# A change to a kernel

A Trainium2 kernel in raw Bass. Each change is traced through the code before it is run; then its result is given, and at the end why.

## The inputs

From the reference program:

~~~python
kernel_name = 'mk_macaron_d1_jaxref_r8_d8ef2b'
_drawn_inputs = setup_inputs
def setup_inputs(seed: int=0):
    np.random.seed(seed)
    _w = jnp.asarray
    def _L0_attn_setup():
        import jax, jax.numpy as jnp
        import numpy as np
        D_MODEL = 128
        N_HEADS = 16
        D_HEAD = D_MODEL // N_HEADS
        BATCH = 2
        SEQ = 256
        key = jax.random.key(seed)
        ks = jax.random.split(key, 5)
        s = 1.0 / np.sqrt(D_MODEL)
        return {'x': jax.random.normal(ks[0], (BATCH, SEQ, D_MODEL), dtype=jnp.float32), 'W_qkv': jax.random.normal(ks[1], (3 * D_MODEL, D_MODEL), dtype=jnp.float32) * s, 'b_qkv': jax.random.normal(ks[2], (3 * D_MODEL,), dtype=jnp.float32) * 0.01, 'W_out': jax.random.normal(ks[3], (D_MODEL, D_MODEL), dtype=jnp.float32) * s, 'b_out': jax.random.normal(ks[4], (D_MODEL,), dtype=jnp.float32) * 0.01}
    _L0_attn_in = _L0_attn_setup()
    def _L0_ffn_setup():
        import jax, jax.numpy as jnp
        import numpy as np
        B, S, D = (2, 256, 128)
        H, E, P, K = (8, 8, 128, 2)
        SCALE = 1.0 / np.sqrt(P)
        def _get_sel_gate(x, w, route_scale):
            logits = jnp.einsum('bsd,ed->bse', x, w).astype(jnp.float32)
            raw = logits.reshape(x.shape[0], x.shape[1], H, E)
            probs = jax.nn.sigmoid(raw)
            vals, idx = jax.lax.top_k(probs, K)
            vals = vals / jnp.clip(vals.sum(-1, keepdims=True), 1e-09)
            vals = vals * route_scale
            gate = (jax.nn.one_hot(idx, E, dtype=vals.dtype) * vals[..., None]).sum(-2)
            return gate
        key = jax.random.key(seed)
        ks = jax.random.split(key, 8)
        std = 1.0 / np.sqrt(D)
        return {'x': jax.random.normal(ks[0], (B, S, D), jnp.float32), 'q_w': jax.random.normal(ks[1], (H * P, D), jnp.float32) * std, 'k_w': jax.random.normal(ks[2], (H * P, D), jnp.float32) * std, 'v_w': jax.random.normal(ks[3], (H * E, D, P), jnp.float32) * std, 'o_w': jax.random.normal(ks[4], (H * E, P, D), jnp.float32) * (1.0 / np.sqrt(H * P)), 'sel_v_w': jax.random.normal(ks[5], (H * E, D), jnp.float32) * std, 'sel_o_w': jax.random.normal(ks[6], (H * E, D), jnp.float32) * std, 'route_scale': jnp.ones((1,), jnp.float32)}
    _L0_ffn_in = _L0_ffn_setup()
    _d = {'L0_attn_x': _L0_attn_in['x'], 'L0_attn_W_qkv': _L0_attn_in['W_qkv'], 'L0_attn_b_qkv': _L0_attn_in['b_qkv'], 'L0_attn_W_out': _L0_attn_in['W_out'], 'L0_attn_b_out': _L0_attn_in['b_out'], 'L0_ffn_q_w': _L0_ffn_in['q_w'], 'L0_ffn_k_w': _L0_ffn_in['k_w'], 'L0_ffn_v_w': _L0_ffn_in['v_w'], 'L0_ffn_o_w': _L0_ffn_in['o_w'], 'L0_ffn_sel_v_w': _L0_ffn_in['sel_v_w'], 'L0_ffn_sel_o_w': _L0_ffn_in['sel_o_w'], 'L0_ffn_route_scale': _L0_ffn_in['route_scale']}
    _x0 = _d['L0_attn_x']
    _d['L0_attn_x'] = jax.random.normal(jax.random.fold_in(jax.random.key(seed), 1), (4, 512, 128), dtype=_x0.dtype)
    del _x0
    return _d
def setup_inputs(seed=0):
    import zlib
    import numpy as np
    out = dict(_drawn_inputs(seed))
    spreads = {}
    factors = {'L0_attn_b_qkv': 5.929, 'L0_attn_b_out': 5.428}
    for name, (base, spread) in spreads.items():
        noise = np.random.default_rng([zlib.crc32(name.encode()), seed]).standard_normal(out[name].shape)
        drawn = base * np.exp(spread * noise) if base else spread * noise
        out[name] = jnp.asarray(drawn.astype(out[name].dtype))
    for name, factor in factors.items():
        out[name] = (out[name] * factor).astype(out[name].dtype)
    return out
~~~

## The kernel

This version passes the check below. Parts that the changes do not touch are left out, as marked.

~~~python
from contextlib import ExitStack
import numpy as np
import concourse.bass as bass
from concourse import mybir
F32 = mybir.dt.float32
F32R = mybir.dt.float32r
ALU = mybir.AluOpType
ACT = mybir.ActivationFunctionType
AX = mybir.AxisListType
B, S, D = 4, 512, 128
P = 128
QT = S // P
H, E = 8, 8
HE = H * E
G = 4
NH, DH = 16, 8
NG, GH = 4, 4
R = 32
LN_EPS = 1e-5
FFN_SCALE = 1.0 / float(np.sqrt(P))
MHA_SCALE = 1.0 / float(np.sqrt(DH))
UNITS = H * QT
MU = NG * QT * GH
class Chain:
    def __init__(self, eng, sem):
        self.eng, self.sem, self.done, self.base = eng, sem, 0, 0
    def then(self, ins):
        ins.then_inc(self.sem, 1)
        self.done += 1
        return ins
    def settle(self):
        self.eng.wait_ge(self.sem, self.base + self.done)
    def link(self, ins):
        self.then(ins)
        self.settle()
    def enter(self, i, per):
        self.before, self.per = self.done + 0, per
        self.base, self.done = i * per + self.before, 0
    def leave(self, trips):
        assert self.done == self.per, (self.done, self.per)
        self.base, self.done = 0, self.before + trips * self.per
def macaron_kernel(nc, x, W_qkv, b_qkv, W_out, b_out, q_w, k_w, v_w, o_w, sel_v_w, sel_o_w, route_scale, out):
    ctx = ExitStack()
    with ctx:
        def sb(name, shape, dt=F32, at=ctx):
            return at.enter_context(nc.sbuf_tensor(name, shape, dt))
        def sem(name):
            return ctx.enter_context(nc.semaphore(name))
        xs = sb("xs", [P, B * QT, D])
        wv = sb("wv", [P, 2, HE, P], F32R)
        wo = sb("wo", [P, 2, HE, D], F32R)
# ... lines 52 to 66 left out
        xn = sb("xn", [P, QT, D])
        cnt = sb("cnt", [P, QT * 2 * H, E])
        cmp_ = sb("cmp", [P, QT * 2 * H, E])
        gsum = sb("gsum", [P, QT * 2 * H])
# ... lines 71 to 77 left out
        xhl = sb("xhl", [D, 2, S], F32R)
# ... lines 79 to 86 left out
            chl = sb("chl", [P, 2, S], F32R, base)
# ... lines 88 to 117 left out
        bank = [ctx.enter_context(nc.psum_tensor(f"bank{i}", [P, 512], F32)) for i in range(8)]
        gb = bank[0:4]
# ... lines 120 to 153 left out
        pt_act = sem("pt_act")
        pt_dve = sem("pt_dve")
        av_mm = sem("av_mm")
# ... lines 157 to 159 left out
        v0_mm = sem("v0_mm")
        v1_mm = sem("v1_mm")
        o0_mm = sem("o0_mm")
        o1_mm = sem("o1_mm")
        v_act = sem("v_act")
        v_dve = sem("v_dve")
        o_act = sem("o_act")
        o_dve = sem("o_dve")
        v_fold = sem("v_fold")
        o_acc = sem("o_acc")
        x_ffn = sem("x_ffn")
# ... lines 171 to 195 left out
        SMALL = 9 * 16
        block = ctx.enter_context(nc.Block())
        @block.sync
        def _(sp):
# ... lines 200 to 215 left out
            with sp.Fori(0, B) as b:
                sp.wait_ge(x_ffn, b + (B + 2))
                sp.dma_start(out_v[:, bass.ts(b, QT), :], xs[:, bass.ts(b, QT), :]).then_inc(stored, 16)
            sp.wait_ge(stored, 16 * B)
        @block.tensor
        def _(pe):
            mm, tr = nc.tensor.matmul, nc.tensor.transpose
            def split3(o, hi, lo, rhi, rlo):
                mm(o, hi, rhi, start=True, stop=False)
                mm(o, hi, rlo, start=False, stop=False)
                return mm(o, lo, rhi, start=False, stop=True)
            def prep_transpose(n, free):
                pe.wait_ge(xn_ready, n + 1)
                free()
                for k in range(QT):
                    last = tr(qc[:, k * P:(k + 1) * P], xn[:, k, :], ident[:])
                last.then_inc(xt_mm, 1)
            def prep_logits(n):
                pe.wait_ge(xt_ready, n + 1)
                for k in range(QT):
                    last = mm(qc[:, k * P:(k + 1) * P], xT[:, k * P:(k + 1) * P], selT[:], start=True, stop=True)
                last.then_inc(lg_mm, 1)
# ... lines 238 to 257 left out
            def ffn_stage(f, b):
                n = 4 * f + b
                t = 8 * f + b
                q, s_, u = 8 * n, UNITS * n, UNITS * n
                def query(h):
                    pe.wait_ge(c_lo, q + h - 1) if h >= 2 else None
                    split3(qc[:], mh[:, 0, h, :], mh[:, 1, h, :], xhl[:, 0, :], xhl[:, 1, :]).then_inc(q_mm, 1)
                def score(h, k):
                    i = QT * h + k
                    if k == 0:
                        pe.wait_ge(q_lo, q + h + 1)
                    if i >= 2:
                        pe.wait_ge(s_exp, s_ + i - 1)
                    c = slice(k * P, (k + 1) * P)
                    split3(sbk[i % 2][:], qhl[:, 0, c], qhl[:, 1, c], xhl[:, 0, :], xhl[:, 1, :]).then_inc(s_mm, 1)
                def values(h, k):
                    i = QT * h + k
                    c = slice(k * P, (k + 1) * P)
                    for half, (done, free) in enumerate(((v0_mm, v_act), (v1_mm, v_dve))):
                        if i >= 1:
                            pe.wait_ge(free, u + i)
                        e = slice(h * E + half * G, h * E + (half + 1) * G)
                        split3(gb[half][:], xhl[:, 0, c], xhl[:, 1, c], wv[:, 0, e, :], wv[:, 1, e, :]).then_inc(done, 1)
                def transposes(h, k):
                    i = QT * h + k
                    pe.wait_ge(s_exp, s_ + i + 1)
                    if i >= 1:
                        pe.wait_ge((pt_act, pt_dve)[(i - 1) % 2], 16 * n + (i - 1) // 2 + 1)
                    for c in range(QT):
                        last = tr(tb[:, c * P:(c + 1) * P], pp[:, i % 2, c * P:(c + 1) * P], ident[:])
                    last.then_inc(t_mm, 1)
                def context(h):
                    pe.wait_ge(pt_act, 16 * n + 2 * h + 2)
                    pe.wait_ge(pt_dve, 16 * n + 2 * h + 2)
                    pe.wait_ge(v_fold, u + QT * (h + 1))
                    if h < H - 1:
                        pe.wait_ge(q_lo, q + h + 2)
                    for c in range(QT):
                        last = mm(qc[:], vv[:, h % 2, c, :], pt[:, c, :], start=(c == 0), stop=(c == QT - 1))
                    last.then_inc(av_mm, 1)
                def outputs(h, k):
                    i = QT * h + k
                    c = slice(k * P, (k + 1) * P)
                    if k == 0:
                        pe.wait_ge(c_lo, q + h + 1)
                    if i == 0:
                        pe.wait_ge(x_ffn, n + 1)
                    for half, (done, free) in enumerate(((o0_mm, o_act), (o1_mm, o_dve))):
                        if i >= 1:
                            pe.wait_ge(free, u + i)
                        e = slice(h * E + half * G, h * E + (half + 1) * G)
                        split3(gb[2 + half][:], chl[:, 0, c], chl[:, 1, c], wo[:, 0, e, :], wo[:, 1, e, :]).then_inc(done, 1)
                pe.wait_ge(prep_done, t + 1)
                if f == 1:
                    pe.wait_ge(x_mha, B + 1)
                query(0)
                for k in range(QT):
                    values(0, k)
                for h in range(H):
                    for k in range(QT):
                        score(h, k)
                        if h < H - 1:
                            if k == QT - 1:
                                query(h + 1)
                            values(h + 1, k)
                        if k >= 1:
                            transposes(h, k - 1)
                        if h >= 1:
                            outputs(h - 1, k)
                        if (h, k) == (3, 0):
                            prep_transpose(t + 1, lambda: pe.wait_ge(c_lo, q + 3))
                        if (h, k) == (3, 2):
                            prep_logits(t + 1)
                            pe.wait_ge(lg_exp, t + 2)
                    transposes(h, QT - 1)
                    context(h)
                for k in range(QT):
                    outputs(H - 1, k)
            def mha_stage(b):
                t = B + b
                m = MU * b
                def stack(g):
                    for c, w in enumerate((wqs, wks)):
                        n = 2 * g + c
                        if n >= 1:
                            pe.wait_ge(qkf_ready, 2 * NG * b + n)
                        mm(qc[:], w[:, g, :], xT[:], start=True, stop=True).then_inc(qk_mm, 1)
                def score(i):
                    g, k, j = i // (QT * GH), i // GH % QT, i % GH
                    if i % (QT * GH) == 0:
                        pe.wait_ge(qk_ready, 2 * NG * b + 2 * g + 2)
                    if i >= GH:
                        pe.wait_ge(m_exp, m + i - GH + 1)
                    r = slice(R * j, R * j + R)
                    mm(bank[j][:], qk[r, g % 2, 0, k * P:(k + 1) * P], qk[r, g % 2, 1, :],
                       start=True, stop=True).then_inc(ms_mm, 1)
                def transposes(i):
                    pe.wait_ge(m_exp, m + i + 1)
                    if i >= 2:
                        pe.wait_ge((mpt_act, mpt_dve)[i % 2], MU // 2 * b + i // 2)
                    for c in range(QT):
                        last = tr(sbk[i % 2][:, c * P:(c + 1) * P], pm[:, i % GH, c * P:(c + 1) * P], ident[:])
                    last.then_inc(mt_mm, 1)
                def context(g, k):
                    a = QT * g + k
                    pe.wait_ge(mpt_act, MU // 2 * b + GH // 2 * (a + 1))
                    pe.wait_ge(mpt_dve, MU // 2 * b + GH // 2 * (a + 1))
                    if k == 0 and g == 0:
                        pe.wait_ge(vext_ready, b + 1)
                    if k == 0 and g >= 1:
                        pe.wait_ge(ot_ready, NG * b + g)
                    for c in range(QT):
                        for j in range(GH):
                            last = mm(tb[R * j:R * j + R, k * P:(k + 1) * P], vext[:, c, GH * g + j, :],
                                      ptm[:, j, c, :], start=(c == 0), stop=(c == QT - 1), skip_group_check=True)
                    last.then_inc(mav_mm, 1)
                def out_transposes(g):
                    pe.wait_ge(ot_ready, NG * b + g + 1)
                    if g < NG - 1:
                        pe.wait_ge(qkf_ready, 2 * NG * b + 2 * min(g + 2, NG))
                    for k in range(QT):
                        last = tr(qc[:, k * P:(k + 1) * P], oT[:, k * P:(k + 1) * P], ident[:])
                    last.then_inc(ott_mm, 1)
                pe.wait_ge(xt_ready, t + 1)
                pe.wait_ge(lg_exp, t + 1)
                pe.wait_ge(prep_done, t + 1)
                pe.wait_ge(x_ffn, B + 1)
                pe.wait_ge(x_mha, b + 1)
                for k in range(QT):
# ... lines 387 to 390 left out
                LEAD = 3
# ... lines 392 to 431 left out
        def _(act):
            activation = nc.scalar.activation
            def prep(n):
                act.wait_ge(xt_mm, n + 1)
                activation(xT[:], qc[:], ACT.Copy).then_inc(xt_ready, 1)
            def prep_exp(n):
                act.wait_ge(lg_mm, n + 1)
                activation(xn[:].rearrange("p t d -> p (t d)"), qc[:], ACT.Exp, scale=-1.0).then_inc(lg_exp, 1)
            act.wait_ge(mh_mm, 1)
            for h in range(2):
# ... lines 442 to 451 left out
            def ffn_stage(f, b):
                n = 4 * f + b
                t = 8 * f + b
                q, u = 8 * n, UNITS * n
                def query(h):
                    act.wait_ge(q_mm, q + h + 1)
                    activation(qhl[:, 0, :], qc[:], ACT.Copy).then_inc(q_hi, 1)
                def context(h):
                    act.wait_ge(av_mm, q + h + 1)
                    activation(chl[:, 0, :], qc[:], ACT.Copy).then_inc(c_hi, 1)
                def values(h, k):
                    i = QT * h + k
                    act.wait_ge(v0_mm, u + i + 1)
                    if i >= 2:
                        act.wait_ge(v_fold, u + i - 1)
                    for e in range(G):
                        last = activation(vt[:, i % 2, e * P:(e + 1) * P], gb[0][:, e * P:(e + 1) * P], ACT.Copy,
                                          scale=gate[:, k, h * E + e:h * E + e + 1])
                    last.then_inc(v_act, 1)
                def softmax(h, k):
                    i = QT * h + k
                    act.wait_ge(s_min, u + i + 1)
                    if i >= 2:
                        act.wait_ge(t_mm, u + i - 1)
                    activation(pp[:, i % 2, :], sbk[i % 2][:], ACT.Exp, bias=nmin[:, h % 2, k:k + 1], scale=-1.0,
                               accum_out=den[:, h % 2, k:k + 1]).then_inc(s_exp, 1)
                def copy_pt(h, k):
                    i = QT * h + k
                    act.wait_ge(t_mm, u + i + 1)
                    if k == 0 and h >= 1:
                        act.wait_ge(av_mm, q + h)
                    activation(pt[:, :, k * P:(k + 1) * P], tb[:].rearrange("p (c q) -> p c q", c=QT),
                               ACT.Copy).then_inc(pt_act, 1)
                def outputs(h, k):
                    i = QT * h + k
                    act.wait_ge(o0_mm, u + i + 1)
                    if k == 0:
                        act.wait_ge(gn_ready, q + h + 1)
                    if h >= 1 and i - QT >= 2:
                        act.wait_ge(o_acc, (UNITS - QT) * n + i - QT - 1)
                    o = acc[:, k, :] if h == 0 else ot[:, i % 2, :]
                    for e in range(G):
                        last = activation(o[:, e * D:(e + 1) * D], gb[2][:, e * D:(e + 1) * D], ACT.Copy,
                                          scale=gn[:, h % 2, k, e:e + 1])
                    last.then_inc(o_act, 1)
                act.wait_ge(prep_done, t + 1)
                act.wait_ge(x_ffn, n + 1)
                if f == 1:
                    act.wait_ge(x_mha, B + 1)
                query(0)
                for k in range(QT):
                    values(0, k)
                for h in range(H):
                    for k in range(QT):
                        softmax(h, k)
                        if h < H - 1:
                            if k == QT - 1:
                                query(h + 1)
                            values(h + 1, k)
                        if k % 2 == 1:
                            copy_pt(h, k - 1)
                        if h >= 1:
                            outputs(h - 1, k)
                        if (h, k) == (3, 0):
                            prep(t + 1)
                        if (h, k) == (3, 2):
                            prep_exp(t + 1)
                    context(h)
                for k in range(QT):
                    outputs(H - 1, k)
            def mha_stage(b):
                t = B + b
                m = MU * b
                def stack(g):
                    for c in range(2):
                        n = 2 * g + c
                        act.wait_ge(qk_mm, 2 * NG * b + n + 1)
                        if n >= 2:
                            act.wait_ge(qk_ready, 2 * NG * b + n - 1)
                        activation(qkf[:, c, :], qc[:], ACT.Identity,
                                   bias=bst[:, c * NG + g:c * NG + g + 1]).then_inc(qkf_ready, 1)
                def softmax(i):
                    act.wait_ge(m_max, m + i + 1)
                    if i >= GH:
                        act.wait_ge(mt_mm, m + i - GH + 1)
                    activation(pm[:, i % GH, :], bank[i % GH][:], ACT.Exp,
                               bias=mmax[:, i % GH:i % GH + 1], scale=-1.0).then_inc(m_exp, 1)
                def copy_pt(i):
                    act.wait_ge(mt_mm, m + i + 1)
                    if i >= GH:
                        act.wait_ge(mav_mm, QT * NG * b + i // GH)
                    activation(ptm[:, i % GH, :, :].rearrange("p c q -> p (c q)"), sbk[i % 2][:],
                               ACT.Copy).then_inc(mpt_act, 1)
                def copy_out(g):
                    act.wait_ge(mav_mm, QT * NG * b + QT * (g + 1))
                    if g >= 1:
                        act.wait_ge(ott_mm, NG * b + g)
                    activation(oT[:], tb[:], ACT.Copy).then_inc(ot_ready, 1)
                act.wait_ge(x_ffn, B + 1)
                act.wait_ge(x_mha, b + 1)
                stack(0)
                for i in range(MU):
                    g, u = i // (QT * GH), i % (QT * GH)
                    softmax(i)
                    if i % 2 == 1:
                        copy_pt(i - 1)
                    if g >= 1 and u == 1:
                        copy_out(g - 1)
                    if g < NG - 1 and u == 7:
                        stack(g + 1)
                    if g == NG - 1 and u == 7:
                        prep(t + 1)
                    if g == NG - 1 and u == 10:
                        prep_exp(t + 1)
                copy_out(NG - 1)
                act.wait_ge(ont_mm, b + 1)
                activation(oT[:], sbk[0][:], ACT.Copy).then_inc(ont_ready, 1)
# ... lines 569 to 572 left out
            with act.Fori(0, B) as b:
                ffn_stage(1, b)
        @block.vector
        def _(dve):
            v = nc.vector
            own = Chain(dve, dve_own)
            PREP = 12 + 3 * (E - 1)
            FFN_OWN = PREP + H
            MHA_OWN = PREP + 3 * NG
            def normalise(n, nb):
                for k in range(QT):
                    last = v.bn_stats(st[:, k, :], xs[:, nb * QT + k, :])
                own.link(last)
                v.memset(tick[:], 0.0)
                for k in range(QT):
                    last = v.bn_aggr(mv[:, k, :], st[:, k, :])
                last.then_inc(mv_ready, 1)
                dve.wait_ge(rstd_ready, n + 1)
                for k in range(QT):
                    last = v.tensor_scalar(xn[:, k, :], xs[:, nb * QT + k, :], mv[:, k, 0:1], rstd[:, k:k + 1],
                                           ALU.subtract, ALU.mult)
                last.then_inc(xn_ready, 1)
            def gates(n):
                pr = xn[:].rearrange("p t (g e) -> p (t g) e", e=E)
                dve.wait_ge(lg_exp, n + 1)
                own.link(v.memset(cnt[:], 0.0))
                own.link(v.tensor_scalar_add(pr, pr, 1.0))
                own.link(v.reciprocal(pr, pr))
                for k in range(1, E):
                    own.link(v.tensor_tensor(cmp_[:, :, 0:E - k], pr[:, :, 0:E - k], pr[:, :, k:E], ALU.is_ge))
                    own.link(v.tensor_tensor(cnt[:, :, k:E], cnt[:, :, k:E], cmp_[:, :, 0:E - k], ALU.add))
                    own.link(v.tensor_tensor(cnt[:, :, 0:E - k], cnt[:, :, 0:E - k], cmp_[:, :, 0:E - k], ALU.subtract))
                M = QT * 2 * H
                own.link(v.tensor_tensor(cmp_[:], cnt[:], thr[:].unsqueeze(1).to_broadcast([P, M, E]), ALU.is_lt))
                own.link(v.tensor_tensor(pr, pr, cmp_[:], ALU.mult))
                own.link(v.tensor_reduce(gsum[:], pr, AX.X, ALU.add))
                own.link(v.tensor_scalar_max(gsum[:], gsum[:], 1e-9))
                own.link(v.reciprocal(gsum[:], gsum[:]))
                own.link(v.tensor_tensor(gsum[:].rearrange("p (t g) -> p t g", t=QT),
                                         gsum[:].rearrange("p (t g) -> p t g", t=QT),
                                         rsb[:].unsqueeze(1).to_broadcast([P, QT, 2 * H]), ALU.mult))
                own.link(v.tensor_tensor(pr, pr,
                                         gsum[:].unsqueeze(2).to_broadcast([P, M, E]), ALU.mult))
            def commit(free):
                free()
                v.tensor_copy(gate[:].rearrange("p t d -> p (t d)"), xn[:].rearrange("p t d -> p (t d)"))
                own.link(v.tensor_copy(xhl[:, 0, :], xT[:]))
                v.tensor_tensor(xhl[:, 1, :], xT[:], xhl[:, 0, :].bitcast(F32), ALU.subtract).then_inc(prep_done, 1)
            v.memset(ones[:], 1.0)
            v.memset(ph[:], -0.5)
            v.memset(eps[:], LN_EPS)
            v.memset(wqs[:], 0.0)
            v.memset(wks[:], 0.0)
            for e in range(E):
                v.memset(thr[:, e:e + 1], float(e - (E - 3)))
            own.link(v.memset(brow[:], 0.0))
            v.tensor_copy(ones[:], ones[:]).then_inc(ones_set, 1)
            v.memset(gsum[:], 0.0).then_inc(x_mha, 1)
            dve.wait_ge(x_first, 16)
            normalise(0, 0)
            dve.wait_ge(small_in, SMALL)
            heads = braw[:].rearrange("p (h c) -> p h c", h=NH)
            for r in range(3):
                c = slice(DH * r, DH * r + DH)
                v.tensor_scalar_mul(brow[0:1, 0:NG, :].rearrange("p g (j r) -> p (g j) r", j=GH)[:, :, c],
                                    heads[:, :, 0:DH], -MHA_SCALE)
                v.tensor_copy(brow[0:1, NG:2 * NG, :].rearrange("p g (j r) -> p (g j) r", j=GH)[:, :, c],
                              heads[:, :, DH:2 * DH])
            v.memset(brow[0:1, 2 * NG, :].rearrange("p (j r) -> p j r", j=GH)[:, :, 2 * DH:3 * DH], -1.0)
# ... lines 642 to 647 left out
            for r in range(3):
                c = slice(DH * r, DH * r + DH)
                v.tensor_scalar_mul(wqs[:].rearrange("p g (j r) -> p (g j) r", j=GH)[:, :, c], wh[:, :, 0:DH], -MHA_SCALE)
                v.tensor_copy(wks[:].rearrange("p g (j r) -> p (g j) r", j=GH)[:, :, c], wh[:, :, DH:2 * DH])
# ... lines 652 to 654 left out
            v.tensor_copy(bvb[:], bank[5][:, 0:NH * DH])
            v.tensor_copy(rsb[:, 0:H], bank[5][:, P:P + 1].to_broadcast([P, H]))
            own.link(v.tensor_scalar_mul(rsb[:, H:2 * H], bank[5][:, P:P + 1].to_broadcast([P, H]), 0.5))
            dve.wait_ge(mh_scaled, 1)
            own.link(v.tensor_copy(mh[:, 0, :, :], mf[:]))
            v.tensor_tensor(mh[:, 1, :, :], mf[:], mh[:, 0, :, :].bitcast(F32), ALU.subtract)
            gates(0)
            for n in range(2 * H):
                w = (wv, wo)[n % 2]
# ... lines 664 to 669 left out
            def ffn_stage(f, b):
# ... lines 671 to 673 left out
                nb = (b + 1) % B
                def query(h):
                    dve.wait_ge(q_hi, q + h + 1)
                    v.tensor_tensor(qhl[:, 1, :], qc[:], qhl[:, 0, :].bitcast(F32), ALU.subtract).then_inc(q_lo, 1)
                def context(h):
                    dve.wait_ge(c_hi, q + h + 1)
                    v.tensor_tensor(chl[:, 1, :], qc[:], chl[:, 0, :].bitcast(F32), ALU.subtract).then_inc(c_lo, 1)
                def row_max(h, k):
                    i = QT * h + k
                    dve.wait_ge(s_mm, u + i + 1)
                    v.tensor_reduce(nmin[:, h % 2, k:k + 1], sbk[i % 2][:], AX.X, ALU.min).then_inc(s_min, 1)
                def values(h, k):
                    i = QT * h + k
                    dve.wait_ge(v1_mm, u + i + 1)
                    dve.wait_ge(v_act, u + i + 1)
                    for e in range(G):
                        o = vt[:, i % 2, e * P:(e + 1) * P]
                        last = v.scalar_tensor_tensor(o, gb[1][:, e * P:(e + 1) * P],
                                                      gate[:, k, h * E + G + e:h * E + G + e + 1], o, ALU.mult, ALU.add)
                    last.then_inc(v_dve, 1)
                def outputs(h, k):
                    i = QT * h + k
                    dve.wait_ge(o1_mm, u + i + 1)
                    dve.wait_ge(o_act, u + i + 1)
                    if k == 0:
                        dve.wait_ge(gn_ready, q + h + 1)
                    row = acc[:, k, :] if h == 0 else ot[:, i % 2, :]
                    for e in range(G):
                        o = row[:, e * D:(e + 1) * D]
                        last = v.scalar_tensor_tensor(o, gb[3][:, e * D:(e + 1) * D],
                                                      gn[:, h % 2, k, G + e:G + e + 1], o, ALU.mult, ALU.add)
                    last.then_inc(o_dve, 1)
                def copy_pt(h, k):
                    i = QT * h + k
                    dve.wait_ge(t_mm, u + i + 1)
                    v.tensor_copy(pt[:, :, k * P:(k + 1) * P], tb[:].rearrange("p (c q) -> p c q", c=QT))\
                        .then_inc(pt_dve, 1)
                def output_gates(h):
                    dve.wait_ge(s_exp, u + QT * (h + 1))
                    own.link(v.reciprocal(rden[:, h % 2, :], den[:, h % 2, :]))
                    v.tensor_tensor(gn[:, h % 2, :, :], gate[:, :, HE + h * E:HE + (h + 1) * E],
                                             rden[:, h % 2, :].unsqueeze(2).to_broadcast([P, QT, E]), ALU.mult)\
                        .then_inc(gn_ready, 1)
                if f == 1:
                    dve.wait_ge(x_mha, B + 1)
                query(0)
                for k in range(QT):
                    values(0, k)
                for h in range(H):
                    for k in range(QT):
                        row_max(h, k)
                        if h < H - 1:
                            if k == QT - 1:
                                query(h + 1)
                            values(h + 1, k)
                        if k == 2:
                            copy_pt(h, 1)
                        if h >= 1:
                            outputs(h - 1, k)
                        if (h, k) == (1, 0):
                            dve.wait_ge(x_ffn, n + 1)
                            normalise(t + 1, nb)
                        if (h, k) == (3, 3):
                            gates(t + 1)
                    copy_pt(h, QT - 1)
                    output_gates(h)
                    context(h)
                commit(lambda: dve.wait_ge(gn_ready, q + H))
                for k in range(QT):
                    outputs(H - 1, k)
            def mha_stage(b):
                t = B + b
                m = MU * b
                nb = (b + 1) % B
                def stack(g):
                    for c in range(2):
                        dve.wait_ge(qkf_ready, 2 * NG * b + 2 * g + c + 1)
                        if g >= 2:
                            dve.wait_ge(ms_mm, m + QT * GH * (g - 1))
                        o = qk[:, g % 2, c, :]
                        own.link(v.tensor_copy(o, qkf[:, c, :]))
                        v.scalar_tensor_tensor(o, o.bitcast(F32), bst[:, 2 * NG + c:2 * NG + c + 1], qkf[:, c, :],
                                               ALU.mult, ALU.add).then_inc(qk_ready, 1)
                def row_max(i):
                    dve.wait_ge(ms_mm, m + i + 1)
                    v.tensor_reduce(mmax[:, i % GH:i % GH + 1], bank[i % GH][:], AX.X, ALU.min).then_inc(m_max, 1)
                def copy_pt(i):
                    dve.wait_ge(mt_mm, m + i + 1)
                    if i >= GH:
                        dve.wait_ge(mav_mm, QT * NG * b + i // GH)
                    v.tensor_copy(ptm[:, i % GH, :, :].rearrange("p c q -> p (c q)"), sbk[i % 2][:])\
                        .then_inc(mpt_dve, 1)
                def over_sums(g):
                    dve.wait_ge(ott_mm, NG * b + g + 1)
                    o = qc[:].rearrange("p (k j r) -> p k j r", k=QT, j=GH)
                    own.link(v.reciprocal(mrd[:], o[:, :, :, DH]))
                    v.tensor_tensor(oN[:, :, GH * g:GH * g + GH, :], o[:, :, :, 0:DH],
                                    mrd[:].unsqueeze(3).to_broadcast([P, QT, GH, DH]), ALU.mult).then_inc(on_ready, 1)
                dve.wait_ge(x_ffn, B + 1)
                v.memset(vext[:, :, :, DH:DH + 1], 1.0)
                v.memset(vext[:, :, :, DH + 1:R], 0.0)
                dve.wait_ge(mv_mm, b + 1)
                v.tensor_tensor(vext[:, :, :, 0:DH], qc[:].rearrange("p (k h c) -> p k h c", k=QT, h=NH),
                                bvb[:].rearrange("p (h c) -> p h c", h=NH).unsqueeze(1).to_broadcast([P, QT, NH, DH]),
                                ALU.add).then_inc(vext_ready, 1)
                stack(0)
                for i in range(MU):
                    g, u = i // (QT * GH), i % (QT * GH)
                    row_max(i)
                    if i % 2 == 0 and i >= 2:
                        copy_pt(i - 1)
                    if g >= 1 and u == 4:
                        over_sums(g - 1)
                    if g < NG - 1 and u == 8:
                        stack(g + 1)
                    if g == 2 and u == 12:
                        normalise(t + 1, nb)
                    if g == NG - 1 and u == 11:
                        gates(t + 1)
                copy_pt(MU - 1)
                over_sums(NG - 1)
                commit(lambda: None)
                dve.wait_ge(proj_mm, b + 1)
                xb = xs[:, bass.ts(b, QT), :]
                v.tensor_tensor(xb, xb, sbk[1][:].rearrange("p (k d) -> p k d", k=QT), ALU.add).then_inc(x_mha, 1)
# ... lines 799 to 811 left out
        def _(pool):
            g_ = nc.gpsimd
            own = Chain(pool, pool_own)
            PREP = 1
            def rstd_(n):
                pool.wait_ge(mv_ready, n + 1)
                own.link(g_.tensor_tensor(ve[:], mv[:, :, 1], eps[:], ALU.add))
                g_.tensor_tensor(rstd[:], ve[:], ph[:], ALU.pow).then_inc(rstd_ready, 1)
            own.link(g_.memset(ident[:], 0.0))
            g_.affine_select(out=ident[:], in_=ident[:], compare_op=ALU.not_equal, fill=1.0, base=0,
                             pattern=[[-1, P]], channel_multiplier=1).then_inc(ident_set, 1)
            g_.memset(ptick[:], 0.0).then_inc(x_ffn, 1)
            pool.wait_ge(ones_set, 1)
            rstd_(0)
            def ffn_stage(f, b):
                n = 4 * f + b
                t = 8 * f + b
                u = UNITS * n
                def fold_values(h, k):
                    i = QT * h + k
                    pool.wait_ge(v_dve, u + i + 1)
                    a = vt[:, i % 2, :]
                    own.link(g_.tensor_tensor(a[:, 0:2 * P], a[:, 0:2 * P], a[:, 2 * P:4 * P], ALU.add))
                    if k == 0 and h >= 2:
                        pool.wait_ge(av_mm, 8 * n + h - 1)
                    g_.tensor_tensor(vv[:, h % 2, k, :], a[:, 0:P], a[:, P:2 * P], ALU.add).then_inc(v_fold, 1)
                def add_outputs(h, k):
                    i = QT * h + k
                    pool.wait_ge(o_dve, u + i + 1)
                    g_.tensor_tensor(acc[:, k, :], acc[:, k, :], ot[:, i % 2, :], ALU.add).then_inc(o_acc, 1)
                for k in range(QT):
                    fold_values(0, k)
                for h in range(H):
                    for k in range(QT):
                        if h < H - 1:
                            fold_values(h + 1, k)
                        if h >= 2:
                            add_outputs(h - 1, k)
                        if (h, k) == (1, 0):
                            rstd_(t + 1)
                for k in range(QT):
                    add_outputs(H - 1, k)
                pool.wait_ge(o_acc, (UNITS - QT) * (n + 1))
                own.link(g_.tensor_tensor(acc[:, :, 0:2 * D], acc[:, :, 0:2 * D], acc[:, :, 2 * D:4 * D], ALU.add))
                own.link(g_.tensor_tensor(acc[:, :, 0:D], acc[:, :, 0:D], acc[:, :, D:2 * D], ALU.add))
                xb = xs[:, bass.ts(b, QT), :]
                g_.tensor_tensor(xb, xb, acc[:, :, 0:D], ALU.add).then_inc(x_ffn, 1)
            FFN_OWN = UNITS + PREP + 2
            with pool.Fori(0, B) as b:
# ... lines 861 to 863 left out
            with pool.Fori(0, B) as b:
                own.enter(b, PREP)
                rstd_(B + b + 1)
            own.leave(B)
            with pool.Fori(0, B) as b:
# ... lines 869 to 871 left out
_INS = ["L0_attn_x", "L0_attn_W_qkv", "L0_attn_b_qkv", "L0_attn_W_out", "L0_attn_b_out", "L0_ffn_q_w", "L0_ffn_k_w",
        "L0_ffn_v_w", "L0_ffn_o_w", "L0_ffn_sel_v_w", "L0_ffn_sel_o_w", "L0_ffn_route_scale"]
def kernel(**inputs):
# ... lines 875 to 878 left out
    for name in _INS:
        a = np.ascontiguousarray(inputs[name])
        arrays[f"in_{name}"] = a
        args.append(nc.dram_tensor(f"in_{name}", a.shape, mybir.dt.from_np(a.dtype), kind="ExternalInput").ap())
    out = nc.dram_tensor("out_x", (B, S, D), F32, kind="ExternalOutput").ap()
# ... lines 884 to 887 left out
~~~

## The check

Each version is built for the chip and then run in the instruction-level simulator with its race detector on. The run must end, and the outputs must be finite and agree with the reference within bounds. A version can fail by a data race, a semaphore race, a deadlock, NaN or inf, wrong values, a read of memory that it has not written, or a refusal by the build. The simulator fills memory that was never written with NaN and refuses most reads of bytes that still belong to an earlier tile.

## Change 1, to the kernel above

~~~diff
--- before.py
+++ after.py
@@ -270,19 +270,19 @@
                         pe.wait_ge(s_exp, s_ + i - 1)
                     c = slice(k * P, (k + 1) * P)
                     split3(sbk[i % 2][:], qhl[:, 0, c], qhl[:, 1, c], xhl[:, 0, :], xhl[:, 1, :]).then_inc(s_mm, 1)
-                def values(h, k):
+                def values(h, k, half):
                     i = QT * h + k
                     c = slice(k * P, (k + 1) * P)
-                    for half, (done, free) in enumerate(((v0_mm, v_act), (v1_mm, v_dve))):
-                        if i >= 1:
-                            pe.wait_ge(free, u + i)
-                        e = slice(h * E + half * G, h * E + (half + 1) * G)
-                        split3(gb[half][:], xhl[:, 0, c], xhl[:, 1, c], wv[:, 0, e, :], wv[:, 1, e, :]).then_inc(done, 1)
+                    done, free = ((v0_mm, v_act), (v1_mm, v_dve))[half]
+                    if i >= 1:
+                        pe.wait_ge(free, u + i)
+                    e = slice(h * E + half * G, h * E + (half + 1) * G)
+                    split3(gb[half][:], xhl[:, 0, c], xhl[:, 1, c], wv[:, 0, e, :], wv[:, 1, e, :]).then_inc(done, 1)
                 def transposes(h, k):
                     i = QT * h + k
                     pe.wait_ge(s_exp, s_ + i + 1)
                     if i >= 1:
-                        pe.wait_ge((pt_act, pt_dve)[(i - 1) % 2], 16 * n + (i - 1) // 2 + 1)
+                        pe.wait_ge((pt_dve, pt_act)[(i - 1) % 2], 16 * n + (i - 1) // 2 + 1)
                     for c in range(QT):
                         last = tr(tb[:, c * P:(c + 1) * P], pp[:, i % 2, c * P:(c + 1) * P], ident[:])
                     last.then_inc(t_mm, 1)
@@ -295,44 +295,54 @@
                     for c in range(QT):
                         last = mm(qc[:], vv[:, h % 2, c, :], pt[:, c, :], start=(c == 0), stop=(c == QT - 1))
                     last.then_inc(av_mm, 1)
-                def outputs(h, k):
+                def outputs(h, k, half):
                     i = QT * h + k
                     c = slice(k * P, (k + 1) * P)
-                    if k == 0:
+                    done, free = ((o0_mm, o_act), (o1_mm, o_dve))[half]
+                    if k == 0 and half == 0:
                         pe.wait_ge(c_lo, q + h + 1)
-                    if i == 0:
+                    if i == 0 and half == 0:
                         pe.wait_ge(x_ffn, n + 1)
-                    for half, (done, free) in enumerate(((o0_mm, o_act), (o1_mm, o_dve))):
-                        if i >= 1:
-                            pe.wait_ge(free, u + i)
-                        e = slice(h * E + half * G, h * E + (half + 1) * G)
-                        split3(gb[2 + half][:], chl[:, 0, c], chl[:, 1, c], wo[:, 0, e, :], wo[:, 1, e, :]).then_inc(done, 1)
+                    if i >= 1:
+                        pe.wait_ge(free, u + i)
+                    e = slice(h * E + half * G, h * E + (half + 1) * G)
+                    split3(gb[2 + half][:], chl[:, 0, c], chl[:, 1, c], wo[:, 0, e, :], wo[:, 1, e, :]).then_inc(done, 1)
                 pe.wait_ge(prep_done, t + 1)
                 if f == 1:
                     pe.wait_ge(x_mha, B + 1)
                 query(0)
                 for k in range(QT):
-                    values(0, k)
+                    values(0, k, 0)
+                    values(0, k, 1)
                 for h in range(H):
+                    more, past = h < H - 1, h >= 1
                     for k in range(QT):
+                        if more:
+                            values(h + 1, k, 0)
+                        if past and k > 0:
+                            outputs(h - 1, k, 0)
                         score(h, k)
-                        if h < H - 1:
-                            if k == QT - 1:
-                                query(h + 1)
-                            values(h + 1, k)
+                        if more:
+                            values(h + 1, k, 1)
+                        if past and k == 0:
+                            outputs(h - 1, k, 0)
+                        if past:
+                            outputs(h - 1, k, 1)
                         if k >= 1:
                             transposes(h, k - 1)
-                        if h >= 1:
-                            outputs(h - 1, k)
                         if (h, k) == (3, 0):
                             prep_transpose(t + 1, lambda: pe.wait_ge(c_lo, q + 3))
                         if (h, k) == (3, 2):
                             prep_logits(t + 1)
+                    transposes(h, QT - 1)
+                    if more:
+                        if h == 3:
                             pe.wait_ge(lg_exp, t + 2)
-                    transposes(h, QT - 1)
+                        query(h + 1)
                     context(h)
                 for k in range(QT):
-                    outputs(H - 1, k)
+                    outputs(H - 1, k, 0)
+                    outputs(H - 1, k, 1)
             def mha_stage(b):
                 t = B + b
                 m = MU * b
@@ -478,7 +488,7 @@
                 def copy_pt(h, k):
                     i = QT * h + k
                     act.wait_ge(t_mm, u + i + 1)
-                    if k == 0 and h >= 1:
+                    if k == 1 and h >= 1:
                         act.wait_ge(av_mm, q + h)
                     activation(pt[:, :, k * P:(k + 1) * P], tb[:].rearrange("p (c q) -> p c q", c=QT),
                                ACT.Copy).then_inc(pt_act, 1)
@@ -502,20 +512,24 @@
                 for k in range(QT):
                     values(0, k)
                 for h in range(H):
+                    more, past = h < H - 1, h >= 1
                     for k in range(QT):
+                        if more:
+                            values(h + 1, k)
+                        if past and k > 0:
+                            outputs(h - 1, k)
                         softmax(h, k)
-                        if h < H - 1:
-                            if k == QT - 1:
-                                query(h + 1)
-                            values(h + 1, k)
-                        if k % 2 == 1:
-                            copy_pt(h, k - 1)
-                        if h >= 1:
+                        if past and k == 0:
                             outputs(h - 1, k)
+                        if k == 2:
+                            copy_pt(h, 1)
                         if (h, k) == (3, 0):
                             prep(t + 1)
                         if (h, k) == (3, 2):
                             prep_exp(t + 1)
+                    copy_pt(h, QT - 1)
+                    if more:
+                        query(h + 1)
                     context(h)
                 for k in range(QT):
                     outputs(H - 1, k)
@@ -579,6 +593,8 @@
             PREP = 12 + 3 * (E - 1)
             FFN_OWN = PREP + H
             MHA_OWN = PREP + 3 * NG
+            M = QT * 2 * H
+            pr = xn[:].rearrange("p t (g e) -> p (t g) e", e=E)
             def normalise(n, nb):
                 for k in range(QT):
                     last = v.bn_stats(st[:, k, :], xs[:, nb * QT + k, :])
@@ -592,17 +608,17 @@
                     last = v.tensor_scalar(xn[:, k, :], xs[:, nb * QT + k, :], mv[:, k, 0:1], rstd[:, k:k + 1],
                                            ALU.subtract, ALU.mult)
                 last.then_inc(xn_ready, 1)
-            def gates(n):
-                pr = xn[:].rearrange("p t (g e) -> p (t g) e", e=E)
+            def sigmoids(n):
                 dve.wait_ge(lg_exp, n + 1)
                 own.link(v.memset(cnt[:], 0.0))
                 own.link(v.tensor_scalar_add(pr, pr, 1.0))
                 own.link(v.reciprocal(pr, pr))
-                for k in range(1, E):
+            def ranks(*distances):
+                for k in distances:
                     own.link(v.tensor_tensor(cmp_[:, :, 0:E - k], pr[:, :, 0:E - k], pr[:, :, k:E], ALU.is_ge))
                     own.link(v.tensor_tensor(cnt[:, :, k:E], cnt[:, :, k:E], cmp_[:, :, 0:E - k], ALU.add))
                     own.link(v.tensor_tensor(cnt[:, :, 0:E - k], cnt[:, :, 0:E - k], cmp_[:, :, 0:E - k], ALU.subtract))
-                M = QT * 2 * H
+            def weights():
                 own.link(v.tensor_tensor(cmp_[:], cnt[:], thr[:].unsqueeze(1).to_broadcast([P, M, E]), ALU.is_lt))
                 own.link(v.tensor_tensor(pr, pr, cmp_[:], ALU.mult))
                 own.link(v.tensor_reduce(gsum[:], pr, AX.X, ALU.add))
@@ -611,8 +627,11 @@
                 own.link(v.tensor_tensor(gsum[:].rearrange("p (t g) -> p t g", t=QT),
                                          gsum[:].rearrange("p (t g) -> p t g", t=QT),
                                          rsb[:].unsqueeze(1).to_broadcast([P, QT, 2 * H]), ALU.mult))
-                own.link(v.tensor_tensor(pr, pr,
-                                         gsum[:].unsqueeze(2).to_broadcast([P, M, E]), ALU.mult))
+                own.link(v.tensor_tensor(pr, pr, gsum[:].unsqueeze(2).to_broadcast([P, M, E]), ALU.mult))
+            def gates(n):
+                sigmoids(n)
+                ranks(*range(1, E))
+                weights()
             def commit(free):
                 free()
                 v.tensor_copy(gate[:].rearrange("p t d -> p (t d)"), xn[:].rearrange("p t d -> p (t d)"))
@@ -706,6 +725,8 @@
                 def copy_pt(h, k):
                     i = QT * h + k
                     dve.wait_ge(t_mm, u + i + 1)
+                    if k == 0 and h >= 1:
+                        dve.wait_ge(av_mm, q + h)
                     v.tensor_copy(pt[:, :, k * P:(k + 1) * P], tb[:].rearrange("p (c q) -> p c q", c=QT))\
                         .then_inc(pt_dve, 1)
                 def output_gates(h):
@@ -720,23 +741,27 @@
                 for k in range(QT):
                     values(0, k)
                 for h in range(H):
+                    more, past = h < H - 1, h >= 1
                     for k in range(QT):
                         row_max(h, k)
-                        if h < H - 1:
-                            if k == QT - 1:
-                                query(h + 1)
+                        if more:
                             values(h + 1, k)
-                        if k == 2:
-                            copy_pt(h, 1)
-                        if h >= 1:
+                        if past:
                             outputs(h - 1, k)
-                        if (h, k) == (1, 0):
-                            dve.wait_ge(x_ffn, n + 1)
-                            normalise(t + 1, nb)
-                        if (h, k) == (3, 3):
-                            gates(t + 1)
-                    copy_pt(h, QT - 1)
+                        if k % 2 == 1:
+                            copy_pt(h, k - 1)
+                    if h == 1:
+                        dve.wait_ge(x_ffn, n + 1)
+                        normalise(t + 1, nb)
+                    if more:
+                        query(h + 1)
                     output_gates(h)
+                    if h == 3:
+                        sigmoids(t + 1)
+                    if h in (4, 5, 6):
+                        ranks(*((1, 2), (3, 4), (5, 6, 7))[h - 4])
+                    if h == 7:
+                        weights()
                     context(h)
                 commit(lambda: dve.wait_ge(gn_ready, q + H))
                 for k in range(QT):
~~~

### Trace

1. The diff, hunk by hunk.
 - PE `values`: takes `half`; banks `gb[0]`/`gb[1]`.
 - PE `transposes`: the `pt_act`/`pt_dve` pair is swapped; bank `tb`.
 - PE `outputs`: takes `half`; `gb[2]`/`gb[3]`, waits on `c_lo` and `x_ffn` only at half 0.
 - PE loop: new order; `query(h+1)` and the `lg_exp` wait move after `transposes(h, 3)`; `qc`.
 - ACT: `copy_pt` now serves k=1 and 3, its `av_mm` guard is at k==1; values and outputs mostly precede softmax; query moves to the head's end.
 - DVE: `gates` is split into `sigmoids`, `ranks`, `weights` over heads 3 to 7; `copy_pt` serves k=0 and 2 with an `av_mm` guard; `normalise` and `query` move to the head's end. Buffers `xn`, `cnt`, `cmp_`, `gsum`, `pt`.

2. Do the copy counts agree across three engines? DVE runs `if k % 2 == 1: copy_pt(h, k - 1)`, so k=0 and k=2. ACT runs `if k == 2: copy_pt(h, 1)` and later `copy_pt(h, QT - 1)`, so k=1 and k=3. As QT=4, even i belongs to DVE and odd i to ACT. `transposes` waits `(pt_dve, pt_act)[(i - 1) % 2]` for `16 * n + (i - 1) // 2 + 1`. At i=1: `pt_dve` ≥ 16n+1, copy 0. At i=2: `pt_act` ≥ 16n+1, copy 1. At i=17: `pt_dve` ≥ 16n+9, copy 16, the ninth even one. At i=31: `pt_dve` ≥ 16n+16, copy 30. At i=0 of the next trip, `context(7)` has already waited for both to reach 16n+16. Each overwrite of `tb` therefore follows its reader.

3. May a copy overwrite `pt` while the previous context reads it? The first DVE copy of head h waits `av_mm` ≥ q+h, which `context(h-1)` gives; k=2 follows it on DVE. The first ACT copy, k=1, has the same guard; k=3 follows. For h=0 of a later trip, ACT waited `av_mm` in its own `context(7)`, and DVE waited `c_hi`, which ACT raises after that. Both writers are covered.

4. Bank `qc`. PE now issues `query(h+1)` after all scores of head h, then `context(h)`. For h=0, `query(1)` has no wait, but `score(0,0)` already waited `q_lo` ≥ q+1, so both readers of query 0 are finished. For h=5, `query(6)` waits `c_lo` ≥ q+5, the end of `context(4)`. `context(h)` waits `q_lo` ≥ q+h+2, raised by DVE after `q_hi`. `prep_transpose` at (3,0) follows `score(3,0)` (`q_lo` ≥ q+4) and waits `c_lo` ≥ q+3. `prep_logits` waits `xt_ready`, and `query(4)` comes after `lg_exp` ≥ t+2. No two uses of the bank overlap.

5. `qhl`: ACT rewrites it after `q_mm` of `query(h+1)`, issued after `score(h,3)`. The Trainium skill (TensorE page) states that matmuls start and complete in program order, so those reads have ended. The same fact serves `chl`: `outputs(h-1,3,1)` precedes `context(h)`, whose `av_mm` gates the ACT write.

6. Does the new PE order form a cycle? Take head h in the middle, k=0: PE issues V0, S, V1, O0, O1. V0 needs ACT's values(h,3); V1 needs DVE's. ACT runs V, softmax, O; DVE runs row_max, V, O. ACT softmax needs row_max, which needs S; DVE V needs V1 and ACT V; ACT O needs O0 and `gn_ready`, given before `context(h-1)` on DVE. All proceed.
 k=1: PE V0, O0 (needs ACT O(0)), S, V1, O1, T(0). ACT V, O, softmax(1); at i≥2 softmax needs T(i-2), the previous head's. DVE row_max, V, O, copy(0), and T(0) needs only softmax(0) and copy of (h-1,3).
 k=2: ACT V, O, softmax(2) (T(0) issued at k=1), copy(1), which needs T(1). PE gives T(1) after S(2), V1, O1; it needs `s_exp` of 1 and DVE copy(0).
 k=3: ACT softmax(3) needs T(1); DVE copy(2) needs T(2), which needs ACT copy(1) and softmax(2). Then T(3) needs softmax(3) and DVE copy(2); ACT copy(3) needs T(3).
 End: PE query, ACT `q_hi`, DVE `q_lo`, PE context, ACT `c_hi`, DVE `c_lo`. No loop is closed.

7. Pool in that schedule. ACT values i wait `v_fold` ≥ u+i-1, fold i-2; Pool's order fold(h+1,k), add(h-1,k) matches DVE's V, O. ACT outputs (h'=h-1,k) wait for the add two places back, whose `o_dve` comes from an earlier DVE step. At (1,0) Pool runs `rstd_` after fold(2,0), needing `mv_ready` from `normalise`, now after the k loop of head 1. Pool is held there; does anything DVE needs first hang on it? During (1,1) to (1,3) ACT values(2,1) need fold 7, done, but values(2,2) need fold i-2=8, which is (2,0), issued before `rstd_`. Values(2,3) need `v_fold` ≥ u+10, nine folds being (2,0), so ten means fold(2,1), i=9.

8. That last point must be followed. At i=11 ACT waits `v_fold` ≥ u+10, so folds 0 to 9. Pool's sequence: folds 0–3 up front, head 0 folds 4–7, (1,0) fold 8, then `rstd_(t+1)`, then (1,1) fold 9. `rstd_` blocks on `mv_ready` ≥ t+2. DVE raises it in `normalise`, placed after row_max(1,3), values(2,3), outputs(0,3) and copy_pt(1,2). DVE values(2,3) wait `v_act` ≥ u+12, which ACT values i=11 raise. ACT i=11 waits for fold 9; fold 9 follows `rstd_` on Pool; `rstd_` waits for DVE; DVE waits for ACT. Is `mv_ready` possibly ahead? Prologue `normalise(0, 0)` gives 1, each preparation gives one, and `rstd_` with t=0 waits for 2, so there is no spare. The previous code ran `normalise` at (1,0) on DVE, right after values(2,0), so the circle was open then. Pool's printed hunk is unchanged.

9. Could another reading of the count break the circle? `if i >= 2: act.wait_ge(v_fold, u + i - 1)` with i = 4·2+3 = 11 gives u+10. Folds available before `rstd_`: 4 + 4 + 1 = 9. Ten is not reached. It happens on the first trip, n=0, on every schedule.

10. Remaining places. DVE own links: normalise 1, sigmoids 3, ranks 3·(2+2+3)=21, weights 7, commit 1, together PREP=33, plus 8 for `output_gates`; the assertion in `leave` holds. `xn`, `cnt` and `gsum` between heads 3 and 7 have no other printed writer. The printed `pr` and `M` are defined before use. ffn_stage, kernel and mha_stage are partly left out; the deciding waits are printed.

11. Weighing: the `pt`, `tb` and `qc` orders close, and the build has nothing new to refuse. The certain fault is the four-step circle ACT values(2,3) → Pool fold(2,1) → Pool `rstd_(1)` → DVE `normalise(1)` → DVE values(2,3) → ACT. The forecast is a stop in head 1 of the first trip, before any output.

Verdict before the run: it deadlocks (chance of passing: 3 in 100).

### Result

The version deadlocked.

~~~text
DeadlockException: Deadlock detected!
simulate(): machine quiescent with 18 timeline(s) still parked — deadlock:
  core 0 I-3627: parked on SemWait { wait: SyncWait { sync_type: semaphore, id: 145, ant_name: Some("v_fold"), wait_mode: sem_ge_reg, wait_value: None, wait_reg: Some("Activation_tmp_3588") }, receive_overhead_ns: 8 }
  core 0 I-418: parked on SemWait { wait: SyncWait { sync_type: semaphore, id: 129, ant_name: Some("s_exp"), wait_mode: sem_ge_reg, wait_value: None, wait_reg: Some("PE_tmp_307") }, receive_overhead_ns: 12 }
  core 0 I-5735: parked on SemWait { wait: SyncWait { sync_type: semaphore, id: 141, ant_name: Some("v_act"), wait_mode: sem_ge_reg, wait_value: None, wait_reg: Some("DVE_tmp_5731") }, receive_overhead_ns: 7 }
[cut]
~~~

## Trying a fix

Step 8 found this circle: I-3627 is ACT's `v_fold` wait, I-5735 DVE's `v_act` wait, I-418 PE's `s_exp` wait behind them. The cut hides Pool's `mv_ready` wait. Pool's `rstd_` must follow head 1's folds; after `fold_values(2, 3)` it matches the moved `normalise`.

~~~diff
--- before.py
+++ after.py
@@ -873,5 +873,5 @@
                         if h >= 2:
                             add_outputs(h - 1, k)
-                        if (h, k) == (1, 0):
+                        if (h, k) == (1, QT - 1):
                             rstd_(t + 1)
                 for k in range(QT):
~~~

Pool now reaches folds 9, 10 and 11 before `rstd_`; each needs only DVE values that precede `normalise`. ACT gets its tenth fold, DVE finishes head 1 and raises `mv_ready`, and Pool answers before head 2. Pool's link count stays the same. The remaining risk is a fault hidden behind this stop in the later heads, though the printed waits on `qc`, `tb`, `pt` and `xn` close there; a pass is likely. Chance of passing: 88 in 100.

The patched version passed the check.

The run confirms that moving `rstd_` opens the circle and that later heads pass in the simulator; the version was not run on a chip. The patch cures the fault and gives up no part of the change, since `mv_ready` rises only after head 1's k loop. "must follow head 1's folds" is too strong: ACT's i = 11 needs ten folds, so a call after `fold_values(2, 1)` would supply enough.

## Why change 1 failed

The rule comes from the code: each engine's stream is in order, so everything behind a blocked wait is blocked with it, and a circle of such waits cannot open.

In the earlier kernel DVE reached `normalise` inside k = 0 of head 1, ahead of the values whose folds stood behind `rstd_` on Pool. That placement kept the circle through ACT, Pool and DVE open. A chip would hang too (not run).

The trace in hindsight. The forecast was right. Steps 7 and 8 decided it, by counting folds. One detail in step 8 is false: DVE formerly ran `normalise` "right after values(2,0)", whereas `outputs(0, 0)` stood between them; the circle was open all the same. Step 6 closed with "No loop is closed" before Pool was included, and steps 7 and 8 put that right. Step 11 miscounts when it speaks of a "four-step circle": its own list names five steps, two on Pool, two on DVE and one on ACT. The failing run does not test the `pt`, `tb` and `qc` orders past head 1; the patched version keeps them and passes, in the simulator only.

To carry over. When a producer of a semaphore is moved later on one engine, find the engine that waits for it at its old place and count what that engine has issued by then against what the moved producer's own predecessors need, through every engine in between.
